# A change to a kernel

A Trainium2 kernel in raw Bass for eight cores. Each change is traced through the code before it is run; then its result is given, and at the end why.

## The inputs

From the reference program:

~~~python
kernel_name = 'mk_adaln_d1_jaxref_1024_9fa5e2'
~~~

The reference program's inputs, by name, type and shape, before any split over the cores:

~~~text
L0_attn_x: float32 [8, 4096, 1024]
L0_attn_ln_gamma: float32 [1024]
L0_attn_ln_beta: float32 [1024]
L0_attn_W_in: float32 [1024, 4096]
L0_attn_b_in: float32 [4096]
L0_attn_conv_w: float32 [4, 2048]
L0_attn_conv_b: float32 [2048]
L0_attn_W_x: float32 [2048, 96]
L0_attn_W_dt: float32 [64, 2048]
L0_attn_b_dt: float32 [2048]
L0_attn_A_log: float32 [2048, 16]
L0_attn_D: float32 [2048]
L0_attn_W_out: float32 [2048, 1024]
L0_attn_b_out: float32 [1024]
L0_ffn_w1: float32 [4096, 1024]
L0_ffn_b1: float32 [4096]
L0_ffn_w2: float32 [1024, 4096]
L0_ffn_b2: float32 [1024]
L0_c: float32 [8, 1024]
L0_wmod: float32 [1024, 6144]
~~~

## The kernel

This version passes the check below. Parts that the changes do not touch are left out, as marked.

~~~python
import contextlib
import numpy as np
import concourse.bass as bass
import concourse.mybir as mybir
from concourse.bass_utils import run_bass_kernel_spmd
from concourse.alu_op_type import AluOpType as OP
F32 = mybir.dt.float32
BF16 = mybir.dt.bfloat16
AF = mybir.ActivationFunctionType
MAGIC = float(3 * 2 ** 22)
L = 4096
DM = 1024
DI = 2048
NS = 16
DTR = 64
HID = 4096
SEC = 512
NSEC = L // SEC
SS = 1024
LENGTH = [512, 1024, 1024, 1024, 512]
NCH = len(LENGTH)
FIRST = [sum(LENGTH[:_c]) // SEC for _c in range(NCH)]
CHUNK = [_c for _c in range(NCH) for _ in range(LENGTH[_c] // SEC)]
BCOL = [512, 0, 0, 0, 0]
G = DI // 128
FT = DM // 128
HT = HID // 128
EPS = 1e-5
PAIR = 2 * FT * 128 + 4 * 128
NU = NCH * G * NS
GU = G * NS
STEPS = {"mod": 0, "in": 108, "rs": 26, "out": 106}
def phase_steps(p):
    if p[0] == "mod":
        return {0: 16, 1: 32}[p[1]]
    return STEPS[p[0]]
PROLOGUE = [("mod", 0), ("in", 0)]
STRETCHES = [(GU - 22, [("in", 1), ("in", 2)]), (22, [("in", 3, 0, 20)]),
             (3 * GU + 10, [("in", 3, 20, 200), ("in", 4), ("mod", 1), ("in", 5), ("rs", 0), ("out", 0), ("in", 6),
                       ("out", 1), ("out", 2), ("in", 7), ("out", 3), ("out", 4)]),
             (GU - 10, [("out", 5), ("out", 6)])]
EPILOGUE = [("out", 7)]
ORDER = list(dict.fromkeys(PROLOGUE + [p[:2] for _n, ps in STRETCHES for p in ps] + EPILOGUE))
BEFORE = {ORDER[i]: ORDER[i - 1] if i else None for i in range(len(ORDER))}
BESIDE = []
for _n, _ps in STRETCHES:
    _all = [(p[:2], i) for p in _ps for i in range(phase_steps(p)) if len(p) == 2 or p[2] <= i < p[3]]
    for _u in range(_n):
        BESIDE.append(_all[len(_all) * _u // _n:len(_all) * (_u + 1) // _n])
FILLS = {"in": "AD" + "AD" + "ADD" * G + "A" + "A" * G,
         "out": "D" * FT + "AD" + "A" * HT + "D" * FT,
         "rs": "A" * FT}
LOADS = {"in": G, "out": FT + 16 + 16, "rs": 16}
F0, W0, LN0 = {}, {}, {}
EMPTIED = ""
_w = _l = 0
for _p in ORDER:
    F0[_p], W0[_p], LN0[_p] = len(EMPTIED), _w, _l
    if _p[0] == "mod":
        EMPTIED += "A" * (16 if _p[1] == 0 else 32)
        _w += 8 if _p[1] == 0 else 16
    else:
        EMPTIED += FILLS[_p[0]]
        _w += LOADS[_p[0]] if _p != ("in", 0) else 0
        _l += {"in": 2, "out": 1, "rs": 0}[_p[0]]
def emptied(f):
    return EMPTIED[:f + 1].count(EMPTIED[f])
EMPTIED_N = [emptied(_f) for _f in range(len(EMPTIED))]
MOD_LOADS = {W0[("mod", _k)] + _j for _k in range(2) for _j in range(8 + 8 * _k)}
LOADED_N = [sum(1 for _v in range(_u % 3, _u + 1, 3) if (_v in MOD_LOADS) == (_u in MOD_LOADS)) for _u in range(_w)]
PIECES = [("w1", j) for j in range(HT)] + [("w2", j) for j in range(HT)]
PIECE_AT = [12 * _k for _k in range(21)]
PIECE_AT += [GU + 5 * _k for _k in range(len(PIECES) + 1 - len(PIECE_AT))]
def piece(u):
    k = sum(1 for v in PIECE_AT if v <= u) - 1
    return k, u - PIECE_AT[k]
def build_program():
    nc = bass.Bass("TRN2", target_bir_lowering=False)
    def din(name, shape):
        return nc.dram_tensor(name, shape, F32, kind="ExternalInput").ap()
    def scratch(name, shape):
        return nc.dram_tensor(name, shape, BF16, kind="Internal").ap()
    xs = din("xs", [NSEC, 128, FT, SEC])
    win = din("win", [128, G * 2048])
    v_taps = din("v_taps", [128, G * 4])
    Wx = din("Wx", [128, G * 128])
    Wdt = din("Wdt", [DTR, DI])
    A_log_t = din("A_log_t", [128, G * NS])
    D_diag = din("D_diag", [128, G * 128])
    W_out = din("W_out", [128, FT * G * 128])
    w1T = din("w1T", [128, HT * FT * 128])
    w2T = din("w2T", [128, FT * HT * 128])
    wmod = din("wmod", [128, 48 * 1024])
# ... lines 94 to 104 left out
    outT = nc.dram_tensor("outT", [DM, L], F32, kind="ExternalOutput").ap()
# ... lines 106 to 113 left out
    PREP_SRC = {"w1": w1T, "w2": w2T}
    PREP_DST = {"w1": w1q_bf, "w2": w2q_bf}
    st = contextlib.ExitStack()
    def sb(name, shape, dtype):
        return st.enter_context(nc.sbuf_tensor(name, shape, dtype))
    def ring(name, n, shape, dtype):
        return [sb(f"{name}{i}", shape, dtype) for i in range(n)]
    c_ones = sb("c_ones", [128, 128], BF16)
    c_eye = sb("c_eye", [128, 128], BF16)
# ... lines 123 to 142 left out
    c_ca1 = sb("c_ca1", [128, FT], F32)
    c_s16cb = sb("c_s16cb", [128, FT], F32)
    c_b16sb = sb("c_b16sb", [128, FT], F32)
    c_eps = sb("c_eps", [128, 1], F32)
# ... lines 147 to 155 left out
    b_modv = sb("b_modv", [128, 48], F32)
# ... lines 157 to 160 left out
    r1f = r1.bitcast(F32)
    r2 = b_u[:, G * SEC:(G + FT) * SEC]
    r3 = b_u[:, (G + FT) * SEC:]
    b_t2 = sb("b_t2", [128, FT * SEC], BF16)
    p_rows = b_t2[0:96, 0:256].bitcast(F32)
    b_x1 = sb("b_x1", [128, FT * SEC], BF16)
    pr_f = b_x1[:, 0:2048].bitcast(F32)
    pr_b = [b_x1[:, 2048 + i * 1024:3072 + i * 1024] for i in range(2)]
    b_m = sb("b_m", [128, SEC], BF16)
    b_v = sb("b_v", [128, SEC], F32)
    b_r = sb("b_r", [128, SEC], BF16)
    b_s = sb("b_s", [128, 7168], BF16)
    r_uraw = [b_s[:, i * 512:(i + 1) * 512] for i in range(2)]
    r_th = [b_s[:, 1024 + i * 1024:2048 + i * 1024].bitcast(F32) for i in range(2)]
    r_sr = [b_s[:, 3072 + i * 512:3584 + i * 512] for i in range(2)]
    r_sp = [b_s[:, i * 1024:(i + 1) * 1024].bitcast(F32) for i in range(3)]
    b_dt = b_s[0:64, 4096:4608]
    b_B = b_s[0:16, 4608:5120]
    b_C = b_s[0:16, 5120:5632]
    r_xt = [b_s[:, i * 1024:(i + 1) * 1024].bitcast(F32) for i in range(3)]
# ... lines 181 to 193 left out
    ps_dA = [st.enter_context(nc.psum_tensor(f"ps_dA{i}", [128, SS], F32)) for i in range(2)]
    ps_y = st.enter_context(nc.psum_tensor("ps_y", [128, SS], F32))
    ps_w = [st.enter_context(nc.psum_tensor(f"ps_w{i}", [128, SEC], F32)) for i in range(2)]
    def sem(name):
        return st.enter_context(nc.semaphore(name))
    s_const = sem("s_const")
    s_cast = sem("s_cast")
# ... lines 201 to 206 left out
    s_pd = sem("s_pd")
# ... lines 208 to 212 left out
    s_fill = sem("s_fill")
    s_evA = sem("s_evA")
    s_evD = sem("s_evD")
    s_half = sem("s_half")
    s_wl = [sem(f"s_wl{i}") for i in range(3)]
    s_wm = [sem(f"s_wm{i}") for i in range(3)]
    s_sq = sem("s_sq")
    s_ln = sem("s_ln")
    s_d = sem("s_d")
    s_z = sem("s_z")
    s_x = sem("s_x")
    s_xb = sem("s_xb")
    s_t2 = sem("s_t2")
    s_t2st = sem("s_t2st")
    s_xn = sem("s_xn")
    s_th = sem("s_th")
    s_srst = [sem(f"s_srst{i}") for i in range(2)]
    s_sust = sem("s_sust")
    s_xd = sem("s_xd")
    s_bcst = sem("s_bcst")
    s_sp = sem("s_sp")
    s_dl = sem("s_dl")
# ... lines 235 to 252 left out
    s_st = sem("s_st")
    s_tmp = sem("s_tmp")
    s_ymm = sem("s_ymm")
    s_yD = sem("s_yD")
    s_yv = sem("s_yv")
    s_yg = sem("s_yg")
    s_ygst = [sem(f"s_ygst{i}") for i in range(2)]
    N_CONST = 11
    N_CAST = 5
    SUMS, PAIRS, XDBL, DTS = 0, 4, 4 + 3 * G, 5 + 3 * G
    OUTS, SUM3, W1S, W2S = 0, FT, FT + 2, FT + 2 + HT
    def wait_empty(eng, f):
        eng.wait_ge(s_evA if EMPTIED[f] == "A" else s_evD, EMPTIED_N[f])
    def wait_used(eng, wl):
        p = [q for q in ORDER if W0[q] <= wl and q != ("in", 0)][-1]
        j = wl - W0[p]
        if p[0] == "mod":
            eng.wait_ge(s_fill, F0[p] + 2 * j + 2)
        elif p[0] == "in":
            eng.wait_ge(s_fill, F0[p] + PAIRS + 3 * j + 3)
        elif p[0] == "rs":
            eng.wait_ge(s_fill, F0[p] + j // 2 + 1)
        elif j < FT:
            eng.wait_ge(s_fill, F0[p] + OUTS + j + 1)
        elif j < FT + 16:
            eng.wait_ge(s_fill, F0[p] + W1S + 2 * (j - FT) + 2)
        elif j % 2 == 0:
            eng.wait_ge(s_half, p[1] * FT + (j - FT - 16) // 2 + 1)
        else:
            eng.wait_ge(s_fill, F0[p] + W2S + (j - FT - 16) // 2 + 1)
    def wait_loaded(eng, wl):
        eng.wait_ge((s_wm if wl in MOD_LOADS else s_wl)[wl % 3], 16 * LOADED_N[wl])
    def wait_r1_free(eng, p):
        b = BEFORE[p]
        while b is not None and b[0] in ("mod", "rs"):
            b = BEFORE[b]
        if b is None:
            return
        if b[0] == "in":
            eng.wait_ge(s_du, 8 * (b[1] + 1))
            eng.wait_ge(s_sust, 64 * (b[1] + 1))
        else:
            eng.wait_ge(s_fill, F0[b] + W2S + FT)
    def in_before(p):
        return sum(1 for q in ORDER[:ORDER.index(p)] if q[0] == "in")
    def out_before(p):
        return sum(1 for q in ORDER[:ORDER.index(p)] if q[0] == "out")
    def sp_program(sp):
        for dst, src in ((c_A, A_log_t), (c_gam, v_gamma), (c_bet, v_beta), (c_biu, v_b_in_u),
                         (c_44b, v_b_dt), (p_bout, v_b_out), (c_b1h, v_b1), (p_b2, v_b2), (p_vc, v_c),
                         (p_rows, v_rows), (c_taps, v_taps)):
            sp.dma_start(out=dst[:], in_=src).then_inc(s_const, 16)
        def load_w(wl, src):
            if wl >= 3:
                wait_used(sp, wl - 3)
            sp.dma_start(out=r_w[wl % 3][:, 0:src.shape[1]], in_=src).then_inc(s_wl[wl % 3], 16)
        def inp(s, i):
            p = ("in", s)
            c = CHUNK[s]
            t0 = (s - FIRST[c]) * SEC
            if i == 0:
                wait_r1_free(sp, p)
                for q in range(4):
                    sp.dma_start(out=r1f[:, q * 1024:(q + 1) * 1024],
                                 in_=xs[s, :, 2 * q:2 * q + 2, :].rearrange("p f t -> p (f t)")).then_inc(s_x, 16)
            if i in (10, 14, 18) or (37 <= i < 76 and (i - 28) % 3 == 0):
                j = (i - 10) // 4 if i < 28 else (i - 28) // 3
                if s == 0:
                    sp.wait_ge(s_win[j], 16)
                    sp.wait_ge(s_tap, j + 1)
                    sp.dma_start(out=win_bf[:, j * PAIR:(j + 1) * PAIR], in_=w_in0[j]).then_inc(s_winst, 16)
                else:
                    if s == 1 and j == 0:
                        sp.wait_ge(s_winst, 16 * G)
                    load_w(W0[p] + j, win_bf[:, j * PAIR:(j + 1) * PAIR])
            if i == 23:
                sp.wait_ge(s_t2, 4 * s + 4)
                sp.dma_start(out=t2_hbm[s], in_=b_t2[:]).then_inc(s_t2st, 16)
            if 38 <= i < 86 and (i - 38) % 3 == 0:
                j = (i - 38) // 3
                sp.wait_ge(s_evD, EMPTIED_N[F0[p] + PAIRS + 3 * j + 1])
                sp.dma_start(out=g_hbm[c][j, :, 3, t0:t0 + SEC], in_=r_sr[j % 2]).then_inc(s_srst[j % 2], 16)
            if 48 <= i < 86 and (i - 48) % 12 == 0:
                j = (i - 48) // 12
                sp.wait_ge(s_evD, EMPTIED_N[F0[p] + PAIRS + 3 * (4 * j + 3) + 2])
                sp.dma_start(out=g_hbm[c][4 * j:4 * j + 4, :, 2, t0:t0 + SEC].rearrange("g p t -> p g t"),
                             in_=r1[:, 4 * j * SEC:(4 * j + 4) * SEC].rearrange("p (g t) -> p g t", t=SEC)
# ... lines 340 to 351 left out
            if 93 <= i < 108 and i % 2 == 1:
# ... lines 353 to 355 left out
                sp.dma_start(out=g_hbm[c][2 * k:2 * k + 2, :, 1, t0:t0 + SEC].rearrange("g p t -> p g t"),
                             in_=r3[:, o:o + 2 * SEC].rearrange("p (g t) -> p g t", t=SEC)
                             ).then_inc(s_dust[k % 2], 16)
        def rs(i):
            if i < 16:
                if i == 0:
                    for k in range(2):
                        sp.wait_ge(s_pst[k], 16 * len(PIECES) // 2)
                load_w(W0[("rs", 0)] + i, w2q_bf[:, i * 2048:(i + 1) * 2048])
        def outp(s, i):
            p = ("out", s)
            if i == 0:
# ... lines 368 to 370 left out
                for k in range(2):
                    sp.wait_ge(s_ygst[k], 16 * (G // 2) * (CHUNK[s] + 1))
                sp.wait_ge(s_t2st, 16 * in_before(p))
                for q in range(4):
                    sp.dma_start(out=r1[:, q * 2048:(q + 1) * 2048],
                                 in_=yg_hbm[s, :, 4 * q:4 * q + 4, :].rearrange("p g t -> p (g t)")
                                 ).then_inc(s_ygl, 16)
                sp.dma_start(out=b_t2[:], in_=t2_hbm[s]).then_inc(s_ygl, 16)
            if i < 16 and i % 2 == 0:
                load_w(W0[p] + i // 2, wout_bf[:, (i // 2) * 2048:(i // 2 + 1) * 2048])
            if i in (1, 2, 3) or (7 <= i < 16 and i % 2 == 1):
                m = i - 1 if i < 4 else (i - 1) // 2
                k = FT * s + m
                if m == 0:
                    sp.wait_ge(s_dl, G * in_before(p))
                if k >= 3:
                    wait_empty(sp, F0[p] + m - 3 if m >= 3 else F0[("out", s - 1)] + FT + m - 3)
                sp.dma_start(out=r_xt[k % 3], in_=xs[s, :, m, :]).then_inc(s_xt[k % 3], 16)
            if i in (22, 24, 26) or (39 <= i < 65 and i % 2 == 1):
                j = (i - 22) // 2 if i < 30 else (i - 33) // 2
# ... lines 391 to 402 left out
        def bg(p, i):
            if p[0] == "in":
                inp(p[1], i)
            elif p[0] == "out":
                outp(p[1], i)
            elif p[0] == "rs":
                rs(i)
        def load_BC(dst, row, c, q, t0, t1, done):
            sp.dma_start(out=dst[:, 2 * q * SS:(2 * q + 2) * SS].rearrange("p (n t) -> p n t", t=SS)
                         [:, :, BCOL[c] + t0:BCOL[c] + t1],
                         in_=bc_hbm[c][row:row + 1, 2 * q:2 * q + 2, t0:t1].broadcast_to((128, 2, t1 - t0))
                         ).then_inc(done[q], 16)
        def load_B(c, q):
            if c >= 1:
                sp.wait_ge(s_bt, (c - 1) * GU + (G - 1) * NS + 2 * q + 2)
            load_BC(b_B16, 0, c, q, SEC if c == 1 else 0, LENGTH[c], s_B)
        def load_C(c, q):
            if c >= 1:
                sp.wait_ge(s_tmp, (c - 1) * GU + (G - 1) * NS + 2 * q + 2)
            load_BC(b_C16, 1, c, q, SEC if c == 1 else 0, LENGTH[c], s_C)
# ... lines 423 to 485 left out
        for i in range(2):
            sp.wait_ge(s_ost[i], 16 * 4 * NSEC)
    def act_program(act):
        act.wait_ge(s_const, 16 * (N_CONST))
        act.activation(p_t[0][:], p_vc[:], AF.Tanh, scale=0.5).then_inc(s_aexp, 1)
        act.activation(st_h[:], c_A[:], AF.Exp).then_inc(s_aexp, 1)
        def mean(f, ln):
            act.wait_ge(s_fill, f + 1)
            act.activation(b_m[:], ps_w[f % 2][:], AF.Identity, scale=1.0 / DM)
            act.activation(b_v[:], ps_w[f % 2][:], AF.Square, scale=1.0 / DM).then_inc(s_evA, 1)
        def log_var(f, ln):
            act.wait_ge(s_evD, EMPTIED_N[f + 1])
            act.activation(b_v[:], b_v[:], AF.Ln, bias=c_eps[:]).then_inc(s_ln, 1)
        def rstd(ln):
            act.wait_ge(s_ln, 2 * ln + 1)
            act.activation(b_r[:], b_v[:], AF.Exp, scale=-0.5).then_inc(s_ln, 1)
        def mod(part, i):
            p = ("mod", part)
            n = 8 if part == 0 else 16
            if 7 <= i < 7 + n:
                for k in range(2):
                    m = 2 * (i - 7) + k
                    f = F0[p] + m
                    act.wait_ge(s_fill, f + 1)
                    act.activation(b_modv[:, 16 * part + m:16 * part + m + 1], ps_w[f % 2][:, 0:1], AF.Identity,
                                   scale=0.5).then_inc(s_evA, 1)
        def inp(s, i):
            p = ("in", s)
            f0 = F0[p]
            ln = LN0[p]
            if 3 <= i < 11:
                q, kind = divmod(i - 3, 2)
                src = r1f[:, q * 1024:(q + 1) * 1024]
                if kind == 0:
                    act.wait_ge(s_x, 64 * (s + 1))
                    act.activation(r2[:, q * 1024:(q + 1) * 1024], src, AF.Identity).then_inc(s_xb, 1)
                else:
                    if q == 0 and in_before(p) >= 1:
                        for k in range(2):
                            act.wait_ge(s_dlst[k], 16 * 4 * in_before(p))
                            act.wait_ge(s_dust[k], 16 * 4 * in_before(p))
                    act.activation(r3[:, q * 1024:(q + 1) * 1024], src, AF.Square).then_inc(s_sq, 1)
            if i == 11:
                mean(f0 + SUMS, ln)
            if i == 13:
                log_var(f0 + SUMS, ln)
            if i == 14:
                rstd(ln)
            if 16 <= i < 24:
                q, kind = divmod(i - 16, 2)
                if kind == 0:
                    act.wait_ge(s_z, 2 * ln + 1 + q // 2)
                    if q == 0:
                        if in_before(p) >= 1:
                            act.wait_ge(s_t2st, 16 * in_before(p))
                        if s == 0:
                            act.wait_ge(s_pd, 10)
                    for ft in (2 * q, 2 * q + 1):
                        a = act.activation(b_t2[:, ft * SEC:(ft + 1) * SEC], r2[:, ft * SEC:(ft + 1) * SEC],
                                           AF.Identity, scale=c_ca1[:, ft:ft + 1], bias=b_modv[:, ft:ft + 1])
                    a.then_inc(s_t2, 1)
                else:
                    act.wait_ge(s_t2, 4 * s + q + 1)
                    act.activation(r3[:, q * 1024:(q + 1) * 1024], b_t2[:, q * 1024:(q + 1) * 1024],
                                   AF.Square).then_inc(s_sq, 1)
            if i == 25:
                mean(f0 + SUMS + 2, ln + 1)
            if i == 27:
                log_var(f0 + SUMS + 2, ln + 1)
            if i == 28:
                rstd(ln + 1)
            if 30 <= i < 34:
                q = i - 30
                act.wait_ge(s_z, 2 * ln + 3 + q // 2)
                for ft in (2 * q, 2 * q + 1):
                    t = r2[:, ft * SEC:(ft + 1) * SEC]
                    a = act.activation(t, t, AF.Identity, scale=c_gam[:, ft:ft + 1], bias=c_bet[:, ft:ft + 1])
                a.then_inc(s_xn, 1)
            if 35 <= i < 83 and (i - 35) % 3 == 0:
                j = (i - 35) // 3
                f = f0 + PAIRS + 3 * j
                act.wait_ge(s_fill, f + 1)
                act.activation(st_halo[s % 2][:, 3 * j:3 * j + 3], ps_w[f % 2][:, SEC - 3:SEC], AF.Identity,
                               bias=c_biu[:, j:j + 1])
                act.activation(r_uraw[j % 2], ps_w[f % 2][:], AF.Identity, bias=c_biu[:, j:j + 1]).then_inc(s_evA, 1)
            if 36 <= i < 84 and (i - 36) % 3 < 2:
                j, kind = divmod(i - 36, 3)
                f = f0 + PAIRS + 3 * j + 1 + kind
                act.wait_ge(s_fill, f + 1)
                k = 2 * (G * s + j) + kind
                if k >= 2:
                    act.wait_ge(s_evD, EMPTIED_N[f - 3] if j >= 1 else EMPTIED_N[f0 + SUMS + 3])
                act.activation(r_th[kind], ps_w[f % 2][:], AF.Tanh, scale=0.5).then_inc(s_th, 1)
            if i == 86:
                f = f0 + XDBL
                act.wait_ge(s_fill, f + 1)
                if in_before(p) >= 1:
                    act.wait_ge(s_bcst, 32 * in_before(p))
                if out_before(p) >= 1:
                    for k in range(2):
                        act.wait_ge(s_ost[k], 16 * 4 * out_before(p))
                act.activation(b_B, ps_w[f % 2][64:80, :], AF.Identity, scale=0.5)
                act.activation(b_C, ps_w[f % 2][96:112, :], AF.Identity, scale=0.5).then_inc(s_xd, 1)
                act.activation(b_dt, ps_w[f % 2][0:64, :], AF.Identity, scale=0.5).then_inc(s_evA, 1)
            if 88 <= i < 106:
                k = i - 90
                if 0 <= k < G:
# ... lines 593 to 596 left out
                    o = (k // 2 % 2 * 2 + k % 2) * SEC
                    act.activation(r3[:, o:o + SEC], r_sp[k % 3], AF.Ln, bias=c_one[:]).then_inc(s_dl, 1)
                k = i - 89
                if 0 <= k < G:
                    act.wait_ge(s_evA, EMPTIED_N[f0 + DTS + k])
                    act.activation(r_sp[k % 3], r_sp[k % 3], AF.Exp, scale=-1.0, bias=c_44[:]).then_inc(s_sp, 1)
                k = i - 88
                if 0 <= k < G:
                    f = f0 + DTS + k
                    act.wait_ge(s_fill, f + 1)
                    if k == 0:
                        act.wait_ge(s_evD, EMPTIED_N[f0 + PAIRS + 3 * G - 1])
                    act.activation(r_sp[k % 3], ps_w[f % 2][:], AF.Relu, scale=-1.0, bias=c_44b[:, k:k + 1]
                                   ).then_inc(s_evA, 1)
        def rs(i):
            if i >= 6 and i % 2 == 0 and i < 22:
                m = (i - 6) // 2
                f = F0[("rs", 0)] + m
                act.wait_ge(s_fill, f + 1)
                act.activation(c_rs[:, m:m + 1], ps_w[f % 2][:, 0:1], AF.Identity).then_inc(s_evA, 1)
        def outp(s, i):
            p = ("out", s)
            f0 = F0[p]
            ln = LN0[p]
            if 5 <= i < 21 and i % 2 == 1:
                m = (i - 5) // 2
                k = FT * s + m
                act.wait_ge(s_xt[k % 3], 16 * (k // 3 + 1))
                act.activation(r_xt[k % 3], r_xt[k % 3], AF.Identity, bias=c_gabo[:, m:m + 1]).then_inc(s_xc, 1)
            if 9 <= i < 22 and (i - 9) % 4 == 0:
                q = (i - 9) // 4
                act.wait_ge(s_evD, EMPTIED_N[f0 + 2 * q + 1])
                if q == 0:
                    for k in range(2):
                        act.wait_ge(s_dlst[k], 16 * 4 * in_before(p))
                        act.wait_ge(s_dust[k], 16 * 4 * in_before(p))
                act.activation(r3[:, q * 1024:(q + 1) * 1024], b_x1[:, q * 1024:(q + 1) * 1024],
                               AF.Square).then_inc(s_sq, 1)
            if i == 22:
                mean(f0 + SUM3, ln)
# ... lines 637 to 672 left out
        def bg(p, i):
            if p[0] == "in":
                inp(p[1], i)
            elif p[0] == "out":
                outp(p[1], i)
            elif p[0] == "rs":
                rs(i)
            else:
                mod(p[1], i)
        def decay(u):
            j, n = divmod(u, NS)
            g = j % G
            if n == 0:
                act.wait_ge(s_g[j % 2], 16 * (j // 2 + 1))
            if u >= 2:
                act.wait_ge(s_scan, u - 1)
            t = LENGTH[j // G]
            act.activation(ps_dA[u % 2][:, 0:t], r_g[j % 2][:, 0:t], AF.Exp, scale=c_A[:, g * NS + n:g * NS + n + 1]
                           ).then_inc(s_dA, 1)
# ... lines 692 to 695 left out
        for u in range(NU + 8):
# ... lines 697 to 709 left out
            if k < len(PIECES):
# ... lines 711 to 713 left out
                if r == 4:
                    act.wait_ge(s_pv, k + 1)
                    if k >= 2:
                        act.wait_ge(s_pst[k % 2], 16 * (k // 2))
                    act.activation(pr_b[k % 2], pr_f, AF.Identity, bias=c_nmagic[:]).then_inc(s_pc, 1)
        for p in EPILOGUE:
            for i in range(phase_steps(p)):
                bg(p, i)
    def dve_program(dve):
# ... lines 723 to 729 left out
        dve.wait_ge(s_aexp, 2)
        dve.scalar_tensor_tensor(p_t[1][:], p_t[0][:], 1.0, p_vc[:], op0=OP.add, op1=OP.mult).then_inc(s_pd, 1)
        dve.wait_ge(s_pd, 1)
        dve.tensor_copy(p_scbf[:], p_t[1][:]).then_inc(s_pd, 1)
        dve.tensor_scalar(c_A[:], st_h[:], -1.0, None, op0=OP.mult).then_inc(s_cset, 1)
        dve.wait_ge(s_cset, 1)
        dve.memset(st_h[:], 0.0)
        dve.tensor_scalar(c_44b[:], c_44b[:], -1.0, 44.0, op0=OP.mult, op1=OP.add)
        dve.tensor_copy(c_rows[:], p_rows[:]).then_inc(s_pd, 1)
        dve.wait_ge(s_pd, 3)
        dve.tensor_tensor(p_rows[0:64, :], p_rows[0:64, :], c_rows[0:64, :], OP.subtract).then_inc(s_pd, 1)
        dve.wait_ge(s_pd, 4)
        dve.tensor_copy(c_rows[0:64, :], p_rows[0:64, :]).then_inc(s_pd, 1)
        dve.wait_ge(s_pd, 5)
        dve.tensor_tensor(p_rows[0:32, :], p_rows[0:32, :], c_rows[0:32, :], OP.subtract).then_inc(s_pd, 1)
        dve.wait_ge(s_pd, 6)
        dve.tensor_copy(c_rows[0:32, :], p_rows[0:32, :]).then_inc(s_pd, 1)
        dve.wait_ge(s_cast, 16 * N_CAST)
        dve.tensor_scalar(c_eye4[:], c_eye[:], 4.0, None, op0=OP.mult).then_inc(s_cset, 1)
        for j in range(G):
            for k in range(4):
# ... lines 751 to 753 left out
        def quant_bias(b, first):
            dve.tensor_scalar(b[:], b[:], 64.0, MAGIC, op0=OP.mult, op1=OP.add).then_inc(s_pd, 1)
            dve.wait_ge(s_pd, first + 1)
            dve.tensor_scalar(b[:], b[:], MAGIC - 128.0, MAGIC + 127.0, op0=OP.max, op1=OP.min).then_inc(s_pd, 1)
            dve.wait_ge(s_pd, first + 2)
        def var(f):
            dve.wait_ge(s_evA, EMPTIED_N[f])
            dve.wait_ge(s_fill, f + 2)
            dve.scalar_tensor_tensor(b_v[:], ps_w[(f + 1) % 2][:], 1.0 / DM, b_v[:], op0=OP.mult, op1=OP.subtract
                                     ).then_inc(s_evD, 1)
        def diff(src, half):
            o = half * 4 * SEC
            dve.tensor_tensor(r2[:, o:o + 4 * SEC].rearrange("p (f t) -> p f t", t=SEC),
                              src[:, o:o + 4 * SEC].rearrange("p (f t) -> p f t", t=SEC),
                              b_m[:].unsqueeze(1).broadcast_to((128, 4, SEC)), OP.subtract).then_inc(s_d, 1)
        def norm(ln, half):
            o = half * 4 * SEC
            dve.wait_ge(s_ln, 2 * ln + 2)
            dve.wait_ge(s_d, 2 * ln + 1 + half)
            t = r2[:, o:o + 4 * SEC].rearrange("p (f t) -> p f t", t=SEC)
            dve.tensor_tensor(t, t, b_r[:].unsqueeze(1).broadcast_to((128, 4, SEC)), OP.mult).then_inc(s_z, 1)
        def inp(s, i):
            p = ("in", s)
            f0 = F0[p]
            ln = LN0[p]
            if s == 0 and i == 2:
                wait_empty(dve, F0[("mod", 0)] + 15)
                dve.tensor_scalar(c_ca1[:], b_modv[:, FT:2 * FT], 1.0, None, op0=OP.add).then_inc(s_pd, 1)
                quant_bias(c_b1h, 8)
            if i == 12:
                var(f0 + SUMS)
            if i in (12, 13):
                diff(r1f, i - 12)
            if i in (15, 16):
                norm(ln, i - 15)
            if i == 26:
                var(f0 + SUMS + 2)
            if i in (26, 27):
                diff(b_t2, i - 26)
            if i in (29, 30):
                norm(ln + 1, i - 29)
            if 37 <= i < 85 and (i - 37) % 3 < 2:
                j, kind = divmod(i - 37, 3)
                f = f0 + PAIRS + 3 * j + 1 + kind
                dve.wait_ge(s_th, 2 * (G * s + j) + kind + 1)
                k = G * s + j
                if kind == 0:
                    if k >= 2:
                        dve.wait_ge(s_srst[j % 2], 16 * (k // 2))
                    dst = r_sr[j % 2]
                else:
                    dst = r1[:, j * SEC:(j + 1) * SEC]
                dve.scalar_tensor_tensor(dst, r_th[kind], 1.0, ps_w[f % 2][:], op0=OP.add, op1=OP.mult
                                         ).then_inc(s_evD, 1)
            if 92 <= i < 108 and i % 2 == 0:
                k = (i - 92) // 2
# ... lines 810 to 813 left out
                dve.tensor_tensor(r3[:, 4 * SEC + o:4 * SEC + o + 2 * SEC], r3[:, o:o + 2 * SEC],
                                  r1[:, 2 * k * SEC:(2 * k + 2) * SEC], OP.mult).then_inc(s_du, 1)
        PD1 = 10
        def gate(dst, col, first):
            src = b_modv[:, col:col + FT]
            dve.tensor_scalar(p_t[2][:], src, -1.0, None, op0=OP.mult).then_inc(s_pd, 1)
            dve.wait_ge(s_pd, first + 1)
            dve.tensor_tensor(p_t[3][:], p_t[2][:], src, OP.max).then_inc(s_pd, 1)
            dve.wait_ge(s_pd, first + 2)
            dve.tensor_scalar(p_t[4][:], p_t[3][:], 0.25, None, op0=OP.max).then_inc(s_pd, 1)
            dve.tensor_scalar(p_t[5][:], src, 0.0, None, op0=OP.is_ge).then_inc(s_pd, 1)
            dve.wait_ge(s_pd, first + 4)
            dve.tensor_scalar(p_t[3][:], p_t[5][:], 2.0, -1.0, op0=OP.mult, op1=OP.add).then_inc(s_pd, 1)
            dve.wait_ge(s_pd, first + 5)
            dve.tensor_tensor(dst[:], p_t[4][:], p_t[3][:], OP.mult).then_inc(s_pd, 1)
            dve.wait_ge(s_pd, first + 6)
        def mod(part, i):
# ... lines 831 to 833 left out
            if i == 25:
                wait_empty(dve, F0[p] + 31)
                dve.tensor_scalar(c_b1h[:], c_b1h[:], MAGIC, 0.25, op0=OP.subtract, op1=OP.mult).then_inc(s_pd, 1)
                dve.wait_ge(s_pd, PD1 + 1)
                dve.tensor_scalar(c_b1h[:], c_b1h[:], 128.0, None, op0=OP.add)
# ... lines 839 to 843 left out
            if i == 27:
# ... lines 845 to 848 left out
                dve.tensor_scalar(c_b2q[:], p_b2[:], MAGIC, 1.0 / 64.0, op0=OP.subtract, op1=OP.mult
                                  ).then_inc(s_pd, 1)
        def rs(i):
            if i == 22:
                wait_empty(dve, F0[("rs", 0)] + FT - 1)
                dve.wait_ge(s_pd, PD1 + 16)
                dve.scalar_tensor_tensor(p_t[1][:], c_rs[:], -0.125, c_b2q[:], op0=OP.mult, op1=OP.add
                                         ).then_inc(s_pd, 1)
                dve.wait_ge(s_pd, PD1 + 17)
                dve.tensor_tensor(c_x1b[:], p_t[1][:], c_gb[:], OP.mult).then_inc(s_pd, 1)
        def outp(s, i):
            p = ("out", s)
# ... lines 861 to 897 left out
        def bg(p, i):
            if p[0] == "in":
                inp(p[1], i)
            elif p[0] == "out":
                outp(p[1], i)
            elif p[0] == "rs":
                rs(i)
            else:
                mod(p[1], i)
# ... lines 907 to 923 left out
        for u in range(NU + 8):
# ... lines 925 to 933 left out
            if n == 4 and j >= 1:
                dve.wait_ge(s_yv, j)
                t = LENGTH[(j - 1) // G]
                dve.tensor_tensor(r_yg[(j - 1) % 2][:, 0:t], r_yg[(j - 1) % 2][:, 0:t],
                                  r_g[(j - 1) % 2][:, 3 * t:4 * t], OP.mult).then_inc(s_yg, 1)
            if u + 1 < NU:
                inject(u + 1)
            if u < NU:
# ... lines 942 to 951 left out
                dve.tensor_tensor_scan(r_h[u % 3][:, 0:t], ps_dA[u % 2][:, 0:t], r_bt[u % 3][:, 0:t], st_h[:, col:col + 1],
                                       op0=OP.mult, op1=OP.add).then_inc(s_scan, 1)
        for p in EPILOGUE:
            for i in range(phase_steps(p)):
                bg(p, i)
    def pe_program(pe):
        def open_bank(f):
            if f >= 2:
                wait_empty(pe, f - 2)
            return ps_w[f % 2]
        def mod(part, i):
            p = ("mod", part)
            n = 8 if part == 0 else 16
            if 6 <= i < 6 + n:
# ... lines 966 to 969 left out
                for k in range(2):
                    f = F0[p] + 2 * (i - 6) + k
                    bank = open_bank(f)
                    for t in range(FT):
                        mm = pe.matmul(bank[:, 0:1], r_w[wl % 3][:, (8 * k + t) * 128:(8 * k + t + 1) * 128],
                                       p_scbf[:, t:t + 1], start=(t == 0), stop=(t == FT - 1))
                    mm.then_inc(s_fill, 1)
        def total(bank, src, q):
            for ft in (2 * q, 2 * q + 1):
                mm = pe.matmul(bank[:], c_ones[:], src[:, ft * SEC:(ft + 1) * SEC],
                               start=(ft == 0), stop=(ft == FT - 1))
            if q == 3:
                mm.then_inc(s_fill, 1)
        def inp(s, i):
            p = ("in", s)
            f0 = F0[p]
            ln = LN0[p]
            if 4 <= i < 12:
                q, kind = divmod(i - 4, 2)
                f = f0 + SUMS + kind
                bank = open_bank(f) if q == 0 else ps_w[f % 2]
                if kind == 0:
                    pe.wait_ge(s_xb, 4 * s + q + 1)
                    total(bank, r2, q)
                else:
                    pe.wait_ge(s_sq, 4 * ln + q + 1)
                    total(bank, r3, q)
            if 17 <= i < 25:
                q, kind = divmod(i - 17, 2)
                f = f0 + SUMS + 2 + kind
                bank = open_bank(f) if q == 0 else ps_w[f % 2]
                if kind == 0:
                    pe.wait_ge(s_t2, 4 * s + q + 1)
                    total(bank, b_t2, q)
                else:
                    pe.wait_ge(s_sq, 4 * ln + 4 + q + 1)
                    total(bank, r3, q)
            if 34 <= i < 82:
                j, kind = divmod(i - 34, 3)
                f = f0 + PAIRS + 3 * j + kind
                wl = W0[p] + j
                w = w_in0[j] if s == 0 else r_w[wl % 3]
                if j == 0 and kind == 0:
                    if s == 0:
                        pe.wait_ge(s_cast, 16 * N_CAST)
                        pe.wait_ge(s_cset, 2)
                    pe.wait_ge(s_xn, 4 * s + 4)
# ... lines 1017 to 1032 left out
                else:
# ... lines 1034 to 1043 left out
                    mm = pe.matmul(bank[:], w[:, 2048 + 384:2560], r_uraw[j % 2], start=False, stop=True)
                mm.then_inc(s_fill, 1)
            if i in (84, 85):
                f = f0 + XDBL
                if i == 84:
                    bank = open_bank(f)
                    pe.wait_ge(s_evD, EMPTIED_N[f - 1])
                for k in range((i - 84) * 8, (i - 84) * 8 + 8):
                    mm = pe.matmul(ps_w[f % 2][:], c_Wx[:, k * 128:(k + 1) * 128], r1[:, k * SEC:(k + 1) * SEC],
                                   start=(k == 0), stop=(k == G - 1))
                if i == 85:
                    mm.then_inc(s_fill, 1)
            if 87 <= i < 103:
                k = i - 87
                f = f0 + DTS + k
                bank = open_bank(f)
                if k == 0:
                    wait_empty(pe, f0 + XDBL)
                pe.matmul(bank[:], c_Wdt[:, k * 128:(k + 1) * 128], b_dt, start=True, stop=True).then_inc(s_fill, 1)
        def rs(i):
            if 4 <= i < 20:
                q = i - 4
# ... lines 1066 to 1136 left out
        def bg(p, i):
            if p[0] == "in":
                inp(p[1], i)
            elif p[0] == "out":
                outp(p[1], i)
            elif p[0] == "rs":
                rs(i)
            else:
                mod(p[1], i)
# ... lines 1146 to 1175 left out
        def load_mod(j, wl):
            if wl >= 3:
                wait_used(pool, wl - 3)
            pool.dma_start(out=r_w[wl % 3][:, 0:2048], in_=wmod[:, j * 2048:(j + 1) * 2048]
                           ).then_inc(s_wm[wl % 3], 16)
        for dst, src in ((c_eye, eye), (c_sel, v_sel), (c_Wx, Wx), (c_Wdt, Wdt), (c_Dd, D_diag)):
# ... lines 1182 to 1218 left out
def _vec_tiles(v, ntiles):
    return np.ascontiguousarray(v.reshape(ntiles, 128).T.astype(np.float32))
_prog_cache = {}
def _get_prog():
    if "nc" not in _prog_cache:
        _prog_cache["nc"] = build_program()
    return _prog_cache["nc"]
def make_inputs(args):
# ... lines 1227 to 1229 left out
    def tiles(W):
        K, M = W.shape
        return W.astype(f32).reshape(K // 128, 128, M // 128, 128).transpose(1, 2, 0, 3)
    def diagonals(v):
        n = v.size // 128
        d = np.zeros((128, n, 128), f32)
        r = np.arange(128)
        for i in range(n):
            d[r, i, r] = v[i * 128:(i + 1) * 128]
        return d
# ... lines 1240 to 1251 left out
    shared = {
# ... lines 1253 to 1260 left out
        "v_sel": np.ascontiguousarray(np.tile(np.eye(32, dtype=f32), (3, 1))),
        "v_rows": np.ascontiguousarray(np.tile(rows, (3, 1))),
        "v_gamma": _vec_tiles(ln_g, FT), "v_beta": _vec_tiles(ln_b, FT),
        "v_b_in_u": _vec_tiles(b_in[0:DI], G),
        "v_b_dt": _vec_tiles(b_dt, G),
        "v_b_out": _vec_tiles(b_out, FT), "v_b1": _vec_tiles(b1, HT),
        "v_b2": _vec_tiles(b2, FT),
    }
    in_maps = []
    for b in range(8):
        m = dict(shared)
        m["xs"] = np.ascontiguousarray(
            x[b].T.astype(f32).reshape(FT, 128, NSEC, SEC).transpose(2, 1, 0, 3))
        m["v_c"] = _vec_tiles(c[b], FT)
        in_maps.append(m)
    return in_maps
def kernel(L0_attn_x, L0_attn_ln_gamma, L0_attn_ln_beta, L0_attn_W_in,
           L0_attn_b_in, L0_attn_conv_w, L0_attn_conv_b, L0_attn_W_x,
           L0_attn_W_dt, L0_attn_b_dt, L0_attn_A_log, L0_attn_D,
           L0_attn_W_out, L0_attn_b_out, L0_ffn_w1, L0_ffn_b1, L0_ffn_w2,
           L0_ffn_b2, L0_c, L0_wmod):
    args = (np.asarray(L0_attn_x), np.asarray(L0_attn_ln_gamma),
            np.asarray(L0_attn_ln_beta), np.asarray(L0_attn_W_in),
# ... lines 1284 to 1297 left out
~~~

## The check

Each version is built for the chip and then run in the instruction-level simulator with its race detector on. The run must end, and the outputs must be finite and agree with the reference within bounds. A version can fail by a data race, a semaphore race, a deadlock, NaN or inf, wrong values, a read of memory that it has not written, or a refusal by the build. The simulator fills memory that was never written with NaN and refuses most reads of bytes that still belong to an earlier tile.

## Change 1, to the kernel above

~~~diff
--- before.py
+++ after.py
@@ -47,7 +47,7 @@
     _all = [(p[:2], i) for p in _ps for i in range(phase_steps(p)) if len(p) == 2 or p[2] <= i < p[3]]
     for _u in range(_n):
         BESIDE.append(_all[len(_all) * _u // _n:len(_all) * (_u + 1) // _n])
-FILLS = {"in": "AD" + "AD" + "ADD" * G + "A" + "A" * G,
+FILLS = {"in": "A" * FT + "AD" + "ADD" * G + "A" + "A" * G,
          "out": "D" * FT + "AD" + "A" * HT + "D" * FT,
          "rs": "A" * FT}
 LOADS = {"in": G, "out": FT + 16 + 16, "rs": 16}
@@ -62,7 +62,7 @@
     else:
         EMPTIED += FILLS[_p[0]]
         _w += LOADS[_p[0]] if _p != ("in", 0) else 0
-        _l += {"in": 2, "out": 1, "rs": 0}[_p[0]]
+        _l += {"in": 1, "out": 1, "rs": 0}[_p[0]]
 def emptied(f):
     return EMPTIED[:f + 1].count(EMPTIED[f])
 EMPTIED_N = [emptied(_f) for _f in range(len(EMPTIED))]
@@ -81,6 +81,7 @@
     def scratch(name, shape):
         return nc.dram_tensor(name, shape, BF16, kind="Internal").ap()
     xs = din("xs", [NSEC, 128, FT, SEC])
+    xtok = din("xtok", [NSEC, 4, 128, DM])
     win = din("win", [128, G * 2048])
     v_taps = din("v_taps", [128, G * 4])
     Wx = din("Wx", [128, G * 128])
@@ -168,6 +169,7 @@
     pr_b = [b_x1[:, 2048 + i * 1024:3072 + i * 1024] for i in range(2)]
     b_m = sb("b_m", [128, SEC], BF16)
     b_v = sb("b_v", [128, SEC], F32)
+    t_sum, t_mean, t_var, t_r, t_nb = b_v[:, 0:8], b_v[:, 8:16], b_v[:, 16:20], b_v[:, 20:24], b_v[:, 24:28]
     b_r = sb("b_r", [128, SEC], BF16)
     b_s = sb("b_s", [128, 7168], BF16)
     r_uraw = [b_s[:, i * 512:(i + 1) * 512] for i in range(2)]
@@ -222,6 +224,11 @@
     s_z = sem("s_z")
     s_x = sem("s_x")
     s_xb = sem("s_xb")
+    s_tv = sem("s_tv")
+    s_tq = sem("s_tq")
+    s_tr = sem("s_tr")
+    s_tn = sem("s_tn")
+    s_zt = sem("s_zt")
     s_t2 = sem("s_t2")
     s_t2st = sem("s_t2st")
     s_xn = sem("s_xn")
@@ -259,7 +266,8 @@
     s_ygst = [sem(f"s_ygst{i}") for i in range(2)]
     N_CONST = 11
     N_CAST = 5
-    SUMS, PAIRS, XDBL, DTS = 0, 4, 4 + 3 * G, 5 + 3 * G
+    ZT, SUMS, PAIRS = 0, FT, FT + 2
+    XDBL, DTS = PAIRS + 3 * G, PAIRS + 3 * G + 1
     OUTS, SUM3, W1S, W2S = 0, FT, FT + 2, FT + 2 + HT
     def wait_empty(eng, f):
         eng.wait_ge(s_evA if EMPTIED[f] == "A" else s_evD, EMPTIED_N[f])
@@ -314,7 +322,7 @@
                 wait_r1_free(sp, p)
                 for q in range(4):
                     sp.dma_start(out=r1f[:, q * 1024:(q + 1) * 1024],
-                                 in_=xs[s, :, 2 * q:2 * q + 2, :].rearrange("p f t -> p (f t)")).then_inc(s_x, 16)
+                                 in_=xtok[s, q]).then_inc(s_x, 16)
             if i in (10, 14, 18) or (37 <= i < 76 and (i - 28) % 3 == 0):
                 j = (i - 10) // 4 if i < 28 else (i - 28) // 3
                 if s == 0:
@@ -516,47 +524,57 @@
             if 3 <= i < 11:
                 q, kind = divmod(i - 3, 2)
                 src = r1f[:, q * 1024:(q + 1) * 1024]
-                if kind == 0:
+                if i == 3:
                     act.wait_ge(s_x, 64 * (s + 1))
-                    act.activation(r2[:, q * 1024:(q + 1) * 1024], src, AF.Identity).then_inc(s_xb, 1)
-                else:
-                    if q == 0 and in_before(p) >= 1:
+                    if in_before(p) >= 1:
                         for k in range(2):
                             act.wait_ge(s_dlst[k], 16 * 4 * in_before(p))
                             act.wait_ge(s_dust[k], 16 * 4 * in_before(p))
-                    act.activation(r3[:, q * 1024:(q + 1) * 1024], src, AF.Square).then_inc(s_sq, 1)
-            if i == 11:
+                    act.wait_ge(s_ln, 2 * ln)
+                if kind == 0:
+                    act.activation(r2[:, q * 1024:(q + 1) * 1024], src, AF.Identity,
+                                   accum_out=t_sum[:, q:q + 1]).then_inc(s_xb, 1)
+                else:
+                    act.activation(r3[:, q * 1024:(q + 1) * 1024], src, AF.Square,
+                                   accum_out=t_sum[:, 4 + q:5 + q]).then_inc(s_xb, 1)
+            if i == 13:
+                act.wait_ge(s_tv, 2 * s + 2)
+                act.activation(t_var, t_var, AF.Ln, bias=c_eps[:]).then_inc(s_tr, 1)
+                act.wait_ge(s_tr, 2 * s + 1)
+                act.activation(t_r, t_var, AF.Exp, scale=-0.5).then_inc(s_tr, 1)
+            if i in (15, 16):
+                act.wait_ge(s_tn, s + 1)
+                act.wait_ge(s_xb, 8 * (s + 1))
+                for q in (2 * (i - 15), 2 * (i - 15) + 1):
+                    act.activation(r2[:, q * 1024:(q + 1) * 1024], r1f[:, q * 1024:(q + 1) * 1024], AF.Identity,
+                                   scale=t_r[:, q:q + 1], bias=t_nb[:, q:q + 1]).then_inc(s_zt, 1)
+            if 18 <= i < 22:
+                q = i - 18
+                if q == 0:
+                    if in_before(p) >= 1:
+                        act.wait_ge(s_t2st, 16 * in_before(p))
+                    if s == 0:
+                        act.wait_ge(s_pd, 10)
+                for ft in (2 * q, 2 * q + 1):
+                    f = f0 + ZT + ft
+                    act.wait_ge(s_fill, f + 1)
+                    act.activation(b_t2[:, ft * SEC:(ft + 1) * SEC], ps_w[f % 2][:],
+                                   AF.Identity, scale=c_ca1[:, ft:ft + 1], bias=b_modv[:, ft:ft + 1]
+                                   ).then_inc(s_evA, 1)
+            if 20 <= i < 24:
+                q = i - 20
+                act.wait_ge(s_evA, EMPTIED_N[f0 + ZT + 2 * q + 1])
+                act.activation(r3[:, q * 1024:(q + 1) * 1024], b_t2[:, q * 1024:(q + 1) * 1024],
+                               AF.Square).then_inc(s_sq, 1)
+            if i == 25:
                 mean(f0 + SUMS, ln)
-            if i == 13:
+            if i == 27:
                 log_var(f0 + SUMS, ln)
-            if i == 14:
+            if i == 28:
                 rstd(ln)
-            if 16 <= i < 24:
-                q, kind = divmod(i - 16, 2)
-                if kind == 0:
-                    act.wait_ge(s_z, 2 * ln + 1 + q // 2)
-                    if q == 0:
-                        if in_before(p) >= 1:
-                            act.wait_ge(s_t2st, 16 * in_before(p))
-                        if s == 0:
-                            act.wait_ge(s_pd, 10)
-                    for ft in (2 * q, 2 * q + 1):
-                        a = act.activation(b_t2[:, ft * SEC:(ft + 1) * SEC], r2[:, ft * SEC:(ft + 1) * SEC],
-                                           AF.Identity, scale=c_ca1[:, ft:ft + 1], bias=b_modv[:, ft:ft + 1])
-                    a.then_inc(s_t2, 1)
-                else:
-                    act.wait_ge(s_t2, 4 * s + q + 1)
-                    act.activation(r3[:, q * 1024:(q + 1) * 1024], b_t2[:, q * 1024:(q + 1) * 1024],
-                                   AF.Square).then_inc(s_sq, 1)
-            if i == 25:
-                mean(f0 + SUMS + 2, ln + 1)
-            if i == 27:
-                log_var(f0 + SUMS + 2, ln + 1)
-            if i == 28:
-                rstd(ln + 1)
             if 30 <= i < 34:
                 q = i - 30
-                act.wait_ge(s_z, 2 * ln + 3 + q // 2)
+                act.wait_ge(s_z, 2 * ln + 1 + q // 2)
                 for ft in (2 * q, 2 * q + 1):
                     t = r2[:, ft * SEC:(ft + 1) * SEC]
                     a = act.activation(t, t, AF.Identity, scale=c_gam[:, ft:ft + 1], bias=c_bet[:, ft:ft + 1])
@@ -574,7 +592,7 @@
                 act.wait_ge(s_fill, f + 1)
                 k = 2 * (G * s + j) + kind
                 if k >= 2:
-                    act.wait_ge(s_evD, EMPTIED_N[f - 3] if j >= 1 else EMPTIED_N[f0 + SUMS + 3])
+                    act.wait_ge(s_evD, EMPTIED_N[f - 3] if j >= 1 else EMPTIED_N[f0 + SUMS + 1])
                 act.activation(r_th[kind], ps_w[f % 2][:], AF.Tanh, scale=0.5).then_inc(s_th, 1)
             if i == 86:
                 f = f0 + XDBL
@@ -780,18 +798,26 @@
                 wait_empty(dve, F0[("mod", 0)] + 15)
                 dve.tensor_scalar(c_ca1[:], b_modv[:, FT:2 * FT], 1.0, None, op0=OP.add).then_inc(s_pd, 1)
                 quant_bias(c_b1h, 8)
-            if i == 12:
+            if i == 11:
+                dve.wait_ge(s_xb, 8 * (s + 1))
+                dve.tensor_scalar(t_mean, t_sum, 1.0 / DM, None, op0=OP.mult).then_inc(s_tv, 1)
+                dve.wait_ge(s_tv, 2 * s + 1)
+                if s >= 1:
+                    dve.wait_ge(s_zt, 4 * s)
+                dve.tensor_tensor(t_nb, t_mean[:, 0:4], t_mean[:, 0:4], OP.mult).then_inc(s_tq, 1)
+                dve.wait_ge(s_tq, s + 1)
+                dve.tensor_tensor(t_var, t_mean[:, 4:8], t_nb, OP.subtract).then_inc(s_tv, 1)
+            if i == 13:
+                dve.wait_ge(s_tr, 2 * s + 2)
+                dve.wait_ge(s_tv, 2 * s + 2)
+                dve.scalar_tensor_tensor(t_nb, t_mean[:, 0:4], -1.0, t_r, op0=OP.mult, op1=OP.mult
+                                         ).then_inc(s_tn, 1)
+            if i == 26:
                 var(f0 + SUMS)
-            if i in (12, 13):
-                diff(r1f, i - 12)
-            if i in (15, 16):
-                norm(ln, i - 15)
-            if i == 26:
-                var(f0 + SUMS + 2)
             if i in (26, 27):
                 diff(b_t2, i - 26)
             if i in (29, 30):
-                norm(ln + 1, i - 29)
+                norm(ln, i - 29)
             if 37 <= i < 85 and (i - 37) % 3 < 2:
                 j, kind = divmod(i - 37, 3)
                 f = f0 + PAIRS + 3 * j + 1 + kind
@@ -984,26 +1010,28 @@
             p = ("in", s)
             f0 = F0[p]
             ln = LN0[p]
-            if 4 <= i < 12:
-                q, kind = divmod(i - 4, 2)
-                f = f0 + SUMS + kind
-                bank = open_bank(f) if q == 0 else ps_w[f % 2]
-                if kind == 0:
-                    pe.wait_ge(s_xb, 4 * s + q + 1)
-                    total(bank, r2, q)
-                else:
-                    pe.wait_ge(s_sq, 4 * ln + q + 1)
-                    total(bank, r3, q)
-            if 17 <= i < 25:
-                q, kind = divmod(i - 17, 2)
-                f = f0 + SUMS + 2 + kind
-                bank = open_bank(f) if q == 0 else ps_w[f % 2]
-                if kind == 0:
-                    pe.wait_ge(s_t2, 4 * s + q + 1)
-                    total(bank, b_t2, q)
-                else:
-                    pe.wait_ge(s_sq, 4 * ln + 4 + q + 1)
-                    total(bank, r3, q)
+            if 17 <= i < 21:
+                if i == 17:
+                    pe.wait_ge(s_zt, 4 * (s + 1))
+                    pe.wait_ge(s_cast, 16 * N_CAST)
+                for ft in (2 * (i - 17), 2 * (i - 17) + 1):
+                    f = f0 + ZT + ft
+                    bank = open_bank(f)
+                    for b in range(4):
+                        mm = pe.matmul(bank[:, b * 128:(b + 1) * 128],
+                                       r2[:, b * 1024 + ft * 128:b * 1024 + (ft + 1) * 128], c_eye[:],
+                                       start=True, stop=True)
+                    mm.then_inc(s_fill, 1)
+            if i in (22, 24):
+                f = f0 + SUMS + (i - 22) // 2
+                bank = open_bank(f)
+                for q in range(4):
+                    if i == 22:
+                        pe.wait_ge(s_evA, EMPTIED_N[f0 + ZT + 2 * q + 1])
+                        total(bank, b_t2, q)
+                    else:
+                        pe.wait_ge(s_sq, 4 * ln + q + 1)
+                        total(bank, r3, q)
             if 34 <= i < 82:
                 j, kind = divmod(i - 34, 3)
                 f = f0 + PAIRS + 3 * j + kind
@@ -1271,6 +1299,7 @@
         m = dict(shared)
         m["xs"] = np.ascontiguousarray(
             x[b].T.astype(f32).reshape(FT, 128, NSEC, SEC).transpose(2, 1, 0, 3))
+        m["xtok"] = np.ascontiguousarray(x[b].astype(f32).reshape(NSEC, 4, 128, DM))
         m["v_c"] = _vec_tiles(c[b], FT)
         in_maps.append(m)
     return in_maps
~~~

### Trace

1. The hunks, in order.
- `FILLS["in"]` goes from "AD"+"AD"+… to "A"*FT+"AD"+…, so six more `ps_w` fills per input phase.
- `_l` goes from 2 to 1 per input phase (numbering of `s_ln`, `s_sq`, `s_d`, `s_z`).
- New DRAM input `xtok` [8,4,128,1024].
- `t_sum`, `t_mean`, `t_var`, `t_r`, `t_nb` are views of `b_v` columns 0 to 27.
- Five new semaphores `s_tv`, `s_tq`, `s_tr`, `s_tn`, `s_zt`.
- `ZT, SUMS, PAIRS = 0, 8, 10`, with `XDBL`, `DTS` following.
- SP loads `xtok[s, q]` into `r1f`.
- ACT `inp`: accumulating Identity/Square, token-wise rstd, normalisation into `r2`, evacuation of `ps_w` into `b_t2`, squares, one `mean`/`log_var`/`rstd`. The old block with `a.then_inc(s_t2, 1)` is removed.
- ACT Tanh wait goes from `SUMS + 3` to `SUMS + 1`.
- DVE `inp`: token statistics at steps 11 and 13; one `var`, `diff` pair and `norm` pair remain.
- PE `inp`: transposing matmuls at 17 to 20, sums at 22 and 24. Its waits on `s_t2` go.
- `make_inputs` adds `m["xtok"]`.

2. Fill numbering. The phase string is A×8, then A, D, then 16 times ADD, then A, then A×16. Index 8 (SUMS) is A and index 9 is D. `mean(f0 + SUMS)` increments `s_evA`, and `var` increments `s_evD` for index 9. PAIRS at 10 begins ADD. The growth from 4 to 10 keeps parity. `wait_used` uses the new `PAIRS`. The Tanh wait at `SUMS + 1` names the D at index 9. Consistent.

3. Layer-norm counts with one per input phase. For in 0, ln = 0: `s_sq` gets 4 at ACT steps 20 to 23, and PE waits `4 * ln + q + 1` = 1 to 4. `s_ln` gets 2, and `norm` waits 2*0+2. `s_d` gets 2 and is awaited at 1 and 2. `s_z` gets 2, and ACT step 30 waits `2 * ln + 1 + q // 2` = 1, 1, 2, 2. A later in phase simply has a larger ln. These agree.

4. Token statistics for s = 0. Does every statistic have a writer before its read? ACT steps 3 to 10 run four Identity and four Square instructions, filling `t_sum` columns 0 to 3 and 4 to 7, `s_xb` reaching 8. DVE step 11 waits 8, writes `t_mean` (`s_tv` 1), waits 1, writes `t_nb` (`s_tq` 1), waits 1, writes `t_var` (`s_tv` 2). ACT step 13 waits 2, runs Ln (`s_tr` 1), waits 1, runs Exp into `t_r` (`s_tr` 2). DVE step 13 waits `s_tr` 2 and `s_tv` 2, writes `t_nb` (`s_tn` 1). ACT step 15 waits `s_tn` 1 and `s_xb` 8, and normalises into `r2`, `s_zt` reaching 4. Each row of `xtok[s, q]` is one token with 1024 features, so scale 1/DM and a [P,1] scale and bias per token are right. All closed by the named waits.

5. Do the views collide with the later use of `b_v`? `mean` at ACT step 25 overwrites all of `b_v`. DVE's last read of `t_mean` precedes `s_tn`, which ACT awaited at step 15. ACT's own reads of `t_r` and `t_nb` precede `s_zt` 4, which PE awaits before the fills that ACT awaits at step 18. In a later phase, `act.wait_ge(s_ln, 2 * ln)` at step 3 follows the previous Exp that read `b_v`. No overlap remains.

6. The transposes. PE step 17 waits `s_zt` 4 and `s_cast` 80. For ft = 0 it opens bank f0%2 and writes four 128-column blocks from `r2[:, b * 1024 + 0 : +128]` against `c_eye`. Result: features on partitions, tokens on columns. All use `start=True` in one bank; the Trainium skill's page on PSUM says that the flag clears bits and not data, and nothing accumulates here, so the four blocks stand. Total 512 fp32 columns, one bank. ft = 2 opens after `wait_empty(f - 2)`, ft = 0's evacuation. The last, ft = 7, awaits ft = 5. SUMS awaits ft = 6 and SUMS+1 awaits ft = 7.

7. ACT and PE order around them. At ACT step 18, q = 0 evacuates ft 0 and 1; step 21 evacuates 6 and 7. The square at step 20 waits `EMPTIED_N[f0 + ZT + 1]`, already issued at step 18. PE step 22 waits for evacuations through ft = 7, none of which needs PE step 22. No cycle here. DVE `diff` overwrites `r2` after `var` waits `s_fill` for SUMS+1, which follows the transposes. Ordered.

8. The removed block and its waits. The old ACT code ended each quarter with `a.then_inc(s_t2, 1)`. The new evacuation ends with `.then_inc(s_evA, 1)`. PE and ACT waits on `s_t2` were rewritten to `s_evA`. Is any other wait on `s_t2` left? SP `inp` has:
`if i == 23: sp.wait_ge(s_t2, 4 * s + 4)`
before `sp.dma_start(out=t2_hbm[s], in_=b_t2[:])`. The only SP hunk changes the `xs` load; this line is not in the diff. For s = 0 it asks for `s_t2` >= 4.

9. Could something else raise `s_t2`? In the passing code ACT raises it by exactly 4 per input phase, and the thresholds `4 * s + q + 1` used by PE and ACT told which quarter was ready, so a second unseen increment would have made those waits pass early. The printed lines hold no other increment, and the diff adds none. `s_t2` stays 0.

10. Following the stop. SP issues in order, so at in 0, step 23, it stops for good. It never reaches step 38, where `r_sr` is stored with `s_srst`. DVE for j = 2, kind 0 waits `s_srst[0]` >= 16 and stops. ACT's Tanh for later j waits `s_evD` and stops, then PE waits for empty banks. In any case SP never reaches its final waits and the scan inputs are never loaded. The run cannot end.

11. Remaining places. `xtok` is filled by `make_inputs` in the shape declared, 8×4×128×1024. Lines left out in `inp`, `outp` and `pool_program` do not alter step 8's line. The accumulators and per-partition operands are legal for ScalarE, whose page in the Trainium skill gives both an accumulator output and [128,1] scale and bias. No race was found among the accesses that happen before the stop.

12. Weighing. The fault is certain on every schedule: SP's wait on `s_t2` >= 4 has lost its only increments. Nothing before it shows a race, NaN or build refusal. The forecast is a hang in the first input phase.

Verdict before the run: it deadlocks (chance of passing: 3 in 100).

### Result

The version deadlocked.

~~~text
DeadlockException: Deadlock detected!
simulate(): machine quiescent with 5 timeline(s) still parked — deadlock:
  Core 0: SP is stuck at I-70 (EventSemaphore, just before kernel.py:338): s_t2 (Sem151) is 0 and must be >= 4. Nothing found on this core adds to it.
  Core 0: PL is stuck at I-37068 (EventSemaphore, just before kernel.py:1235): s_C0 (Sem189) is 0 and must be >= 16. SP I-197 (DMACopy, kernel.py:419) would add 16, but comes 127 instructions after I-70, where SP is stuck; 5 more instructions would add to it.
  Core 0: PE is stuck at I-21899 (EventSemaphore, just before kernel.py:1053): s_evD (Sem132) is 5 and must be >= 6. DVE I-10118 (TensorScalarPtr, kernel.py:832) would add 1, but comes 1 instruction after I-10117, where DVE is stuck; 394 more instructions would add to it.
  Core 0: ACT is stuck at I-2845 (EventSemaphore, just before kernel.py:586): s_fill (Sem130) is 35 and must be >= 36. PE I-21907 (Matmult, kernel.py:1053) would add 1, but comes 8 instructions after I-21899, where PE is stuck; 1020 more instructions would add to it.
  Core 0: DVE is stuck at I-10117 (EventSemaphore, just before kernel.py:832): s_srst0 (Sem155) is 0 and must be >= 16. SP I-76 (DMACopy, kernel.py:342) would add 16, but comes 6 instructions after I-70, where SP is stuck; 63 more instructions would add to it.
~~~

## Trying a fix

Step 8 found this fault: SP I-70 is the wait on `s_t2`, which is 0 and must be >= 4, before the `t2_hbm[s]` store. It needs the count of the eighth evacuation into `b_t2`, fill ZT + FT - 1, now kept in `s_evA`. No other printed wait names `s_t2`.

~~~diff
--- before.py
+++ after.py
@@ -335,5 +335,5 @@
                     load_w(W0[p] + j, win_bf[:, j * PAIR:(j + 1) * PAIR])
             if i == 23:
-                sp.wait_ge(s_t2, 4 * s + 4)
+                wait_empty(sp, F0[p] + ZT + FT - 1)
                 sp.dma_start(out=t2_hbm[s], in_=b_t2[:]).then_inc(s_t2st, 16)
             if 38 <= i < 86 and (i - 38) % 3 == 0:
~~~

`EMPTIED` holds "A" at that fill, so `wait_empty` takes `s_evA`, which ACT raises in fill order; all eight writes of `b_t2` precede the store. ACT evacuates at step 21 without needing SP's step 23, so no cycle appears, and the later rewrite still waits for `s_t2st`. The remaining risk is a fault in later phases that the early stop hid: reuse of the `b_v` views, or left-out lines that rest on the old numbering. Chance of passing: 87 in 100.

The patched version passed the check.

The run confirms that the wait has its source again and that the forecast's two risks, reuse of `b_v` and left-out lines on the old numbering, brought no failure; nothing was run on a chip. The patch cures the fault without extra order, since the store reads all eight tiles of `b_t2` and waits for the eighth evacuation. It gives up nothing of the change. `sem("s_t2")` stays declared, and no printed line uses it any more.

## Why change 1 failed

A wait whose increments are gone never passes; the code and the message give this rule. Before the change, ACT raised the old semaphore once per quarter of `b_t2`, which held the store back. A chip would hang too (not run): the Trainium skill's page on debugging hangs names unsatisfiable semaphore waits as a cause.

The trace in hindsight. The forecast was right, by the true cause. Step 8 decided it by finding the unchanged SP wait on `s_t2`; step 9 showed that no printed line raises it.

Step 10 has the tail wrong: "ACT's Tanh for later j waits `s_evD` and stops, then PE waits for empty banks". The Tanh for j = 2 needs `s_evD` 4 and 5, which were reached. PE parks on `s_evD` 6 when it opens fill 35, and ACT then parks on `s_fill` 36, before j = 3's first Identity.

Step 9 rested partly on left-out lines; "Nothing found on this core adds to it" settles that doubt. The patched version's pass bears out step 12, which saw no other fault ahead of the stop.

To carry over. When a change moves a producer's increments to another semaphore, search every engine's program for waits on the old one, including a DMA queue's store of the same buffer, and check that each wait still has a source.
